# A change to a kernel

A Trainium2 kernel in Tile. Each change is traced through the code before it is run; then its result is given, and at the end why.

## The inputs

From the reference program:

~~~python
kernel_name = 'mk_adaln_ffn_d2_seqx_r4_058f0b'
~~~

The reference program's inputs, by name, type and shape:

~~~text
x: float32 [32, 64, 1024]
itok_B_0_7: int32 [32]
itok_B_78_3631: int32 [32]
L0_cond_W: float32 [1024, 1024]
L0_cond_Wr: float32 [8, 1024]
L0_cond_A: float32 [8, 16, 1024]
L0_cond_B: float32 [8, 1024, 16]
L0_ffn_Wq: float32 [64, 1024]
L0_ffn_Wr: float32 [48, 64]
L0_ffn_aux_keys: float32 [256, 64]
L0_ffn_aux_values: float32 [256, 1024]
L0_ffn_Wvd: float32 [64, 1024]
L0_ffn_Wvu: float32 [1024, 64]
L0_ffn_Wu1: float32 [256, 1024]
L0_ffn_bu1: float32 [256]
L0_ffn_Wu2: float32 [1, 256]
L0_ffn_bu2: float32 [1]
L0_ffn_gate_w1: float32 []
L0_ffn_gate_bias: float32 []
L0_ffn_log_rel: float32 [256]
L1_cond_log_dt: float32 [64]
L1_cond_C: float32 [64, 64, 2]
L1_cond_log_A_real: float32 [64, 64]
L1_cond_A_imag: float32 [64, 64]
L1_cond_D: float32 [64]
L1_ffn_c1_w: float32 [16, 1024]
L1_ffn_c2_w: float32 [3584, 16]
L1_ffn_w1: float32 [3584, 1024]
L1_ffn_w2t: float32 [3584, 1024]
~~~

## The kernel

This version passes the check below. Parts that the changes do not touch are left out, as marked.

~~~python
import dataclasses
import math
from contextlib import ExitStack
import numpy as np
import concourse.bass as bass
import concourse.tile as tile
from concourse import mybir
from concourse.bass import ds
from concourse._compat import with_exitstack
from concourse.masks import make_identity
F32 = mybir.dt.float32
F32R = mybir.dt.float32r
BF16 = mybir.dt.bfloat16
F16 = mybir.dt.float16
I32 = mybir.dt.int32
AF = mybir.ActivationFunctionType
ALU = mybir.AluOpType
AX = mybir.AxisListType
PE = mybir.EngineType.PE
DVE = mybir.EngineType.DVE
ACT = mybir.EngineType.Activation
PSUM = bass.MemoryType.PSUM
DRAM = bass.MemoryType.DRAM
P = 128
KT = 8
NCH = 4
CT = 512
NH = 64
NB = 32
KZ = 1152
KOFF = 127
RG = 4
NG = 7
BIG = 1.0e30
MARK = -3.0e38
MAGIC = 12582912.0
TWO_PI = 6.283185
INV2PI = 1.0 / (2.0 * math.pi)
def _bits12(v):
    m, e = math.frexp(v)
    return math.ldexp(round(m * 4096.0) / 4096.0, e)
C_H = _bits12(INV2PI)
C_M = _bits12(INV2PI - C_H)
C_L = INV2PI - C_H - C_M
# ... lines 45 to 47 left out
def _program(ctx: ExitStack, tc: tile.TileContext, a: dict, out: bass.AP):
    nc = tc.nc
    V, S, G, T, D = nc.vector, nc.scalar, nc.gpsimd, nc.tensor, nc.sync
    def f(ap):
        return ap.bitcast(F32)
    const = ctx.enter_context(tc.tile_pool(name="const", bufs=1))
    ps = ctx.enter_context(tc.tile_pool(name="ps", bufs=2, space=PSUM))
    dram = ctx.enter_context(tc.tile_pool(name="dram", bufs=1, space=DRAM))
    def psum(tag, name, bufs=2):
        return ps.tile([P, CT], F32, tag=tag, name=name, bufs=bufs)
    def split(src, hi, lo, lo_eng):
        S.copy(hi, src)
        lo_eng.tensor_tensor(out=lo, in0=src, in1=f(hi), op=ALU.subtract)
    XC = dram.tile([3, P, 8, KT, NH], F32, name="XC")
    Y = dram.tile([NCH - 1, KT, P, CT], F32, name="Y")
    KZS = dram.tile([NH, 2, KZ], F16, name="KZS")
    W1S = dram.tile([28, P, 2, KT * P], F16, name="W1S")
    W2S = dram.tile([NG, KT, P, 2, RG * P], F16, name="W2S")
    C2S = dram.tile([NG, P, CT], F32, name="C2S")
    sh = ctx.enter_context(tc.tile_pool(name="sh", bufs=2))
    dw = ctx.enter_context(tc.tile_pool(name="dw", bufs=2))
    def ytile(name, shape, dt):
        return dw.tile(shape, dt, tag="y", name=name)
    ident = const.tile([P, P], F32, name="ident")
    identr = const.tile([P, P], F32R, name="identr")
    lmask = const.tile([P, KT, NB], F32, name="lmask")
    perm = const.tile([1, NB], I32, name="perm")
    kc = const.tile([1, NCH], I32, name="kc")
    wn = const.tile([P, 60], F32, name="wn")
    xb = const.tile([P, 2], F32, name="xb")
    yn = const.tile([P, 16], F32, name="yn")
    up = const.tile([P, 8], F32, name="up")
    dn = const.tile([P, 8], F32, name="dn")
    fac = const.tile([P, NH], F32, name="fac")
    low = const.tile([P, 16, 64], F32, name="low")
    ga = const.tile([P, 16], F32, name="ga")
    zs = const.tile([P, 16], F32, name="zs")
    iK = const.tile([P, NH], F32, name="iK")
    ones = const.tile([P, P], F32, name="ones")
    expo = const.tile([P, NH], I32, name="expo")
    keep = const.tile([P, CT], BF16, name="keep")
    def t2k(tag, name, dt=F32, bufs=2):
        return sh.tile([P, CT], dt, tag=tag, name=name, bufs=bufs)
    def t1k(tag, name, bufs=2):
        return sh.tile([P, 256], F32, tag=tag, name=name, bufs=bufs)
    def ts(o, i, s1_, op0, s2_=None, op1=None):
        if op1 is None:
            V.tensor_scalar(out=o, in0=i, scalar1=s1_, scalar2=None, op0=op0)
        else:
            V.tensor_scalar(out=o, in0=i, scalar1=s1_, scalar2=s2_, op0=op0, op1=op1)
    def tt(o, x, y, op):
        V.tensor_tensor(out=o, in0=x, in1=y, op=op)
    def stt(o, x, s, y, op0, op1):
        V.scalar_tensor_tensor(out=o, in0=x, scalar=s, in1=y, op0=op0, op1=op1)
    def pow2(up, down, bound, n):
        ts(down, bound, 1.0e-30, ALU.max)
        e = down.bitcast(I32)
        tt(e, e, expo[:, :n], ALU.bitwise_and)
        ts(up.bitcast(I32), e, -1.0, ALU.mult, float((254 + 14) << 23), ALU.add)
        ts(e, e, float(14 << 23), ALU.subtract)
    def pmax(m, n, name):
        pt = psum("m", name)
        T.transpose(pt[0:n, 0:P], m, ident)
        mm = sh.tile([8, 1], F32, tag="mm", name="mm" + name)
        V.tensor_reduce(out=mm[0:n], in_=pt[0:n, 0:P], axis=AX.X, op=ALU.max)
        dg = sh.tile([8, 8], F32, tag="dg", name="dg" + name)
        ts(dg[0:n, 0:n], ident[0:n, 0:n], mm[0:n], ALU.mult)
        T.matmul(pt[:, P : P + n], ones[0:n, :], dg[0:n, 0:n], start=True, stop=True, skip_group_check=True)
        return pt[:, P : P + n]
    def root(o, i):
        ts(o.bitcast(I32), i.bitcast(I32), 0.5, ALU.mult, 532676608.0, ALU.add)
        ts(o, o, 1.02, ALU.mult)
    x1 = ctx.enter_context(tc.tile_pool(name="xp", bufs=1)).tile([P, NB, KT, NH], F32, name="x1")
    wt = x1[:, 0:16].rearrange("p s k h -> p (s k h)").bitcast(F16).rearrange("p (o i d) -> p o i d", i=2, d=KT * P)
    pa_ctx = ExitStack()
    kp = pa_ctx.enter_context(tc.tile_pool(name="kp", bufs=1))
    ac = pa_ctx.enter_context(tc.tile_pool(name="ac", bufs=1))
    aw = pa_ctx.enter_context(tc.tile_pool(name="aw", bufs=2))
    def load(pool, shape, src, name, tag=None, dt=F32, bufs=None):
        t = pool.tile(shape, dt, tag=tag or name, name=name, bufs=bufs)
        D.dma_start(t, src)
        return t
    def stage(shape, src, name, q=None):
        t = aw.tile([P, 1024], F32, tag="stg", name=name)
        n = math.prod(shape[1:])
        v = t[: shape[0], :n]
        if len(shape) == 3:
            v = v.rearrange("p (a b) -> p a b", b=shape[2])
        (q or D).dma_start(v, src)
        return v
# ... lines 138 to 140 left out
    si = ac.tile([NB, NB + 1], I32, name="si")
    G.iota(si[:, 0:NB], pattern=[[1, NB]], base=0, channel_multiplier=0)
    G.iota(si[:, NB : NB + 1], pattern=[[0, 1]], base=0, channel_multiplier=1)
    sf = ac.tile([NB, 4], F32, name="sf")
    lcol, gcol, bcol, rank = (sf[:, i : i + 1] for i in range(4))
    io = ac.tile([NB, NB], F32, name="io")
    lrow = ac.tile([NB, NB], F32, name="lrow")
    so = ac.tile([NB, NB], F32, name="so")
    sw = t2k("hf", "sw")[0:NB, 0:256].rearrange("b (i p) -> b i p", i=2)
    slot = ac.tile([NB, NB], F32, name="slot")
    lensf = ac.tile([P, NB], F32, name="lensf")
    li = ac.tile([P, KT], I32, name="li")
    lf = ac.tile([P, KT], F32, name="lf")
    kq_ = ac.tile([1, NCH, KT], F32, name="kq_")
    kf = ac.tile([1, NCH], F32, name="kf")
    ei = ac.tile([NB, 8], F32, name="ei")
    lbias = ac.tile([P, 16, 8], F32, name="lbias")
# ... lines 158 to 176 left out
    def ktile_counts():
        V.tensor_copy(lf, li)
        tt(kq_, lensf[0:1, 0:NB:8].unsqueeze(2).to_broadcast([1, NCH, KT]), lf[0:1, :].unsqueeze(1).to_broadcast([1, NCH, KT]), ALU.is_gt)
        V.tensor_reduce(out=kf, in_=kq_, axis=AX.X, op=ALU.add)
        ts(kf, kf, -1.0, ALU.add, 0.0, ALU.max)
        V.tensor_copy(kc, kf)
    def prep_lang(c):
        pl = psum("m", f"plang{c}")
        for t in range(4):
            e = t2k("hf", f"le{c}_{t}")[0:NB, 0:128].rearrange("b (s h) -> b s h", h=NH)
            s0 = c * 8 + t * 2
            V.tensor_copy(e, slot[:, s0 : s0 + 2].unsqueeze(2).to_broadcast([NB, 2, NH]))
            T.matmul(pl[:, t * 8 : t * 8 + 8], e.rearrange("b s h -> b (s h)"), ei, start=True, stop=True, skip_group_check=True)
        V.tensor_copy(lbias[:, c * 4 : c * 4 + 4, :], pl[:, 0:32].rearrange("p (t e) -> p t e", e=8))
    awr = ac.tile([P, KT, 272], F16, name="awr")
    fs = ac.tile([P, 32], F32, name="fs")
    fu = ac.tile([P, 12], F32, name="fu")
    fd = ac.tile([P, 12], F32, name="fd")
    fo = ac.tile([P, 2, 9], F32, name="fo")
    uql = ac.tile([P, KT, 320], F32R, name="uql")
# ... lines 197 to 202 left out
    lrel, bu1, wu2 = (ac.tile([P, 256], F32, name=n) for n in ("lrel", "bu1", "wu2"))
    sc = const.tile([P, 6], F32, name="sc")
    s1 = const.tile([P, 16], F32, name="s1")
    s2 = const.tile([P, 16], F32, name="s2")
    le = const.tile([P, 16], F32, name="le")
# ... lines 208 to 213 left out
    def slot_reg(eng, s):
        return eng.value_load(perm[0:1, s : s + 1], min_val=0, max_val=NB - 1)
    def load_slots(n0, n1):
        for s in range(n0, n1):
            bslot[s] = slot_reg(D, s)
    def frob(cols, n, j, m1=None):
        pf = psum("m", f"pf{j}")
        T.matmul(pf[:, 0:n], ones, cols, start=True, stop=True)
        if m1 is None:
            m1 = sh.tile([P, 1], F32, tag="m1", name=f"mf{j}")
        if n > 1:
            V.tensor_reduce(out=m1, in_=pf[:, 0:n], axis=AX.X, op=ALU.add)
        root(m1, m1 if n > 1 else pf[:, 0:1])
        pow2(fu[:, j : j + 1], fd[:, j : j + 1], m1, 1)
    def sumsq_of(src, col, name):
        jk = aw.tile([P, 1024], BF16, tag="sq", name=f"jk{name}")
        n = math.prod(src.shape[1:])
        jk = jk[:, :n] if len(src.shape) == 2 else jk[:, :n].rearrange("p (a b) -> p a b", b=src.shape[2])
        S.activation(jk, src, AF.Square, accum_out=col)
    def combos(i, j0=0, j1=9):
        ts(fo[:, i, j0:j1], fd[:, j0:j1], fd[:, 9 + i : 10 + i], ALU.mult)
    def split16(hi, lo, src, j):
        u = fu[:, j : j + 1]
        S.activation(hi, src, AF.Copy, scale=u)
        stt(lo, src, u, f(hi) if hi.dtype == F32R else hi, ALU.mult, ALU.subtract)
    def load_x(c, j):
        m = (c * 2 + j + 1) % 3
        s0, i0 = (16, 4) if m == 0 else (24, 4 * (m - 1))
        x_ = xr[c, j] = x1[:, s0 : s0 + 8, i0 : i0 + 4, :]
        for s in range(8):
            eng, r = xslot.get(s + 8 * j, xslot[s]) if c == 0 else (D, bslot[c * 8 + s])
            ins = eng.dma_start(x_[:, s], a["xb"][ds(r, 1), :, 4 * j : 4 * j + 4].rearrange("o p k h -> (o p) k h"))
            if eng is D:
                last = ins
        return last
    def split_x(c, q):
        h = xk[c, q] = xhs[0]
        xhs.append(xhs.pop(0))
        for k in range(2):
            hi, lo = (h[:, i, k].rearrange("p (s h) -> p s h", h=NH) for i in range(2))
            split16(hi, lo, xr[c, q // 2][:, :, q % 2 * 2 + k], 9 + min(c, 1))
    xhs = [aw.tile([P, 2, 2, CT], F16, name=f"xh{i}", bufs=1) for i in range(3)]
    for s in (16, 20):
        xhs.append(x1[:, s : s + 4, 0:4, :].rearrange("p s k h -> p s (k h)").bitcast(F16).rearrange("p (i k) t -> p i k t", k=2))
    def load_w(o):
        if o < KT:
            w = wk[o] = kp.tile([P, 1024], F32, tag="s3" if o % 2 else "w3", name=f"wr{o}")
            D.dma_start(w, a["WT"][o])
    def norm_w(o):
        if o < KT:
            sumsq_of(wk[o], fs[:, o : o + 1], f"w{o}")
    def split_w(o):
        if o < KT:
            w = wk.pop(o)
            frob(fs[:, o : o + 1], 1, o)
            if o:
                combos(0, o, o + 1)
            split16(wt[:, o, 0], wt[:, o, 1], w, o)
            os_ = slice(o * P, (o + 1) * P)
            split16(bth[:, os_], btl[:, os_], bt[o // 4][:, o % 4 * P : (o % 4 + 1) * P], o)
        load_w(o + 2)
    def load_misc():
        for t, n in ((lrel, "lrel"), (bu1, "bu1"), (wu2, "Wu2")):
            D.dma_start(t, a[n])
        D.dma_start(sc[:, 0:3], a["sc"])
    def prep_uq():
        V.tensor_copy(uqh[:, :, 320:322], ones[:, 0:16].rearrange("p (k t) -> p k t", t=2))
        for k in range(0, KT, 3):
            n = min(3, KT - k)
            st = stage([P, n, 320], a["U1Q"][:, k : k + n, :], f"uq{k}")
            split(st, uqh[:, k : k + n, 0:320], uql[:, k : k + n, :], V)
    def prep_mask():
        lj = ac.tile([P, KT], I32, name="lj")
        G.iota(lj, pattern=[[P, KT]], base=0, channel_multiplier=1)
        lg_ = ac.tile([P, KT], F32, name="lg_")
        V.tensor_copy(lg_, lj)
        for i in range(KT):
            ts(lmask[:, i, :], lensf, lg_[:, i : i + 1], ALU.is_gt)
    def prep_memory():
        kw = stage([P, 432], a["kw"], "kw", S)
        keysT, wr2T, wr2d = kw[:, 0:256], kw[0:64, 256:304], kw[0:48, 304:432]
        mkt = aw.tile([P, 1024], F32, tag="stg", name="mkt")
# ... lines 296 to 309 left out
        def mm(st, k):
            for s in range(2):
                T.matmul(pv[:, s * 256 : s * 256 + 64], st[:, s * P : (s + 1) * P], st[:, 256:320], start=k == 0 and s == 0, stop=k == KT - 1 and s == 1, skip_group_check=True)
# ... lines 313 to 325 left out
    def pred_load(j):
        if j < NG:
            c2r[j] = t2k("hg", f"c2a{j}")
            D.dma_start(c2r[j], a["c2st"][:, j])
    def prep_pred(j):
        ra = c2r.pop(j)
        rb = t2k("hf", f"c2b{j}", F32R)
        S.copy(rb, ra)
        G.tensor_tensor(out=rb[64:128, :], in0=ra[64:128], in1=f(rb[64:128, :]), op=ALU.subtract)
        D.dma_start(C2S[j], f(rb))
        pred_load(j + 2)
# ... lines 337 to 340 left out
    def norm_load(j):
        if j < len(jobs):
            nst[j] = stage([P, 2, CT] if j < 16 else [P, 1024], jobs[j][0], f"wn{j}")
    def norm(j):
        if j < len(jobs):
            st = nst.pop(j)
            if jobs[j][2]:
                V.tensor_reduce(out=jobs[j][1], in_=st, axis=AX.X, op=ALU.max, apply_absolute_value=True)
            else:
                sumsq_of(st.rearrange("p b k -> p (b k)") if j < 16 else st, jobs[j][1], f"n{j}")
            norm_load(j + 2)
        if j == 15:
            frob(fs[:, 14:30], 16, 10, xb[:, 0:1])
    done = [0]
    def norms_to(n):
        for j in range(done[0], min(n, len(jobs))):
            norm(j)
        done[0] = max(done[0], n)
    b4 = const.tile([P, 4], F32, name="b4")
    def scales():
        m5 = const.tile([P, 5], F32, name="m5")
# ... lines 362 to 365 left out
        mw = const.tile([P, 5], F32, name="mw")
# ... lines 367 to 372 left out
    def scale_x():
        root(b4[:, 3:4], gt["s2"])
        tt(b4[:, 3:4], b4[:, 3:4], xb[:, 1:2], ALU.add)
        pow2(up[:, 3:4], dn[:, 3:4], b4[:, 3:4], 1)
        ts(fac, iK, dn[:, 3:4], ALU.mult)
    _knum = [0]
    def kt(shape, tag, dt=F32, bufs=1):
        _knum[0] += 1
        return kp.tile(shape, dt, tag=tag, name=f"{tag}_{_knum[0]}", bufs=bufs)
    def rnd(o, i):
        ts(o, i, MAGIC, ALU.add)
        ts(o, o, MAGIC, ALU.subtract)
# ... lines 385 to 409 left out
    def wrap(o, i):
        r = kt(list(i.shape), f"wr{i.shape[-1]}_{len(i.shape)}")
        rnd(r, i)
        tt(o, i, r, ALU.subtract)
# ... lines 414 to 430 left out
        are = kt([P, NH], "are")
# ... lines 432 to 468 left out
        sh = kt([P, NH], "sh")
        S.activation(sh, th, AF.Sin, scale=TWO_PI / 2)
# ... lines 471 to 537 left out
    HB = 8
    kq = []
    def gtt(o, x, y, op):
        G.tensor_tensor(out=o, in0=x, in1=y, op=op)
    def ktables(hb):
        hs = slice(hb * HB, (hb + 1) * HB)
        def bh(t, n):
            return t[:, hs].unsqueeze(1).unsqueeze(3).to_broadcast([P, n, HB, 32])
# ... lines 546 to 586 left out
    def kstore():
        tt(kd[:, :, 0], kd[:, :, 0], dpd, ALU.add)
        khl = kt([P, 1024], "s3")[:, 0:CT].bitcast(F16).rearrange("p (i g q) -> p i g q", i=2, q=32)
        S.copy(khl[:, 0], kd)
        tt(khl[:, 1], kd, khl[:, 0], ALU.subtract)
        for j in range(4):
            for i in range(2):
                d3 = bass.AP(tensor=KZS.tensor, offset=KZS.offset + j * 2 * KZ + i * KZ + KOFF, ap=[[32, 32], [8 * KZ, 16], [1, 32]])
                D.dma_start(d3, khl[j * 32 : (j + 1) * 32, i])
# ... lines 596 to 601 left out
    def base(c, o, q):
        if q == 0:
            pbs[c, o] = psum("b", f"pb{c}_{o}")
        pb, w = pbs[c, o], wt[:, o]
        for j in range(2):
            k = 2 * q + j
            ks = slice(k * P, (k + 1) * P)
            xh, xl = (xk[c, q][:, i, j] for i in range(2))
            T.matmul(pb, w[:, 0, ks], xh, start=k == 0, stop=False)
            T.matmul(pb, w[:, 0, ks], xl, start=False, stop=False)
            T.matmul(pb, w[:, 1, ks], xh, start=False, stop=False)
    pgs = {}
    def gates(c, ts_, ks):
        for t in ts_:
            if 0 in ks:
                pgs[t] = psum("m", f"pg{c}_{t}")
            for k in ks:
                for i in range(2):
                    T.matmul(pgs[t][:, :272], xk[c, k // 2][:, i, k % 2, t * P : (t + 1) * P], awr[:, k, :], start=k == 0 and i == 0, stop=k == KT - 1 and i == 1)
    def gates_out(c, ts_):
        if 0 in ts_:
            hgt[c] = aw.tile([P, 4, 136], F32, tag="gs", name=f"gs{c}", bufs=1)
        for t in ts_:
            d_ = fo[:, min(c, 1), 8:9]
            S.activation(hgt[c][:, t], pgs[t][:, 136:272], AF.Copy, scale=d_)
            stt(hgt[c][:, t], pgs[t][:, 0:136], d_, hgt[c][:, t], ALU.mult, ALU.add)
    def pick(c):
        def g8(name, n=8):
            return aw.tile([P, 4, n], F32, tag=name, name=f"{name}{c}", bufs=1)
# ... lines 631 to 648 left out
    def hgT(c):
        pt = psum("m", f"phg{c}")
        for t in range(4):
            T.transpose(pt[:, t * P : (t + 1) * P], hgt[c][:, t, 0:128], ident)
        hh, hl = yb_[:, 2560:3072], yb_[:, 3072:3584]
        split(pt, hh, hl, V)
        hgt[c] = hh, hl
    def lora(c, o):
        os_ = slice(o * P, (o + 1) * P)
        hh, hl = hgt[c]
        pb = pbs[c, o]
        T.matmul(pb, bth[:, os_], hh, start=False, stop=False)
        T.matmul(pb, bth[:, os_], hl, start=False, stop=False)
        T.matmul(pb, btl[:, os_], hh, start=False, stop=True)
    def evac(c, o):
        pb = pbs.pop((c, o))
        d_ = fo[:, min(c, 1), o : o + 1]
        ch = aw.tile([P, CT], F32R, tag="ch", name=f"ch{c}_{o}", bufs=1) if o % 2 else yb_[:, 3584:4096]
        cl = aw.tile([P, CT], F32R, tag="cl", name=f"cl{c}_{o}")
        S.activation(ch, pb, AF.Copy, scale=d_)
        stt(cl, pb, d_, f(ch), ALU.mult, ALU.subtract)
        if o == 0:
            accs[c] = aw.tile([P, CT], F32, tag="acc", name=f"acc{c}", bufs=1)
        sq = aw.tile([P, CT], F32, tag="sq", name=f"sq{c}_{o}") if o else accs[c]
# ... lines 673 to 681 left out
    def tokm(c, o):
        if o == 0:
            pts[c] = [psum(f"t{t}", f"pt{c}_{t}", 1) for t in range(4)]
        ch, cl = chl.pop((c, o))
        for t in range(4):
            tsl = slice(t * P, (t + 1) * P)
            pt = pts[c][t]
            T.matmul(pt[:, :322], ch[:, tsl], uqh[:, o, :], start=o == 0, stop=False)
            T.matmul(pt[:, :320], ch[:, tsl], uql[:, o, :], start=False, stop=False)
            T.matmul(pt[:, :322], cl[:, tsl], uqh[:, o, :], start=False, stop=o == KT - 1)
    def evac_q(c):
        prv[c]["q"] = t2k("rst", f"q{c}", F32R)
        for t in range(4):
            q = prv[c]["q"][:, t * P : (t + 1) * P]
            split(pts[c][t][:, 256:320], q[:, 0:64], q[:, 64:128], V)
            V.tensor_copy(s1[:, c * 4 + t : c * 4 + t + 1], pts[c][t][:, 320:321])
    def evac_u(c):
        prv[c] = {"u": []}
        for j in range(2):
            u = t2k("hg", f"u{c}_{j}").rearrange("p (t v) -> p t v", v=256)
            for t in range(2):
                tt(u[:, t], pts[c][2 * j + t][:, 0:256], bu1, ALU.add)
            S.activation(u, u, AF.Gelu_apprx_tanh)
            prv[c]["u"].append(u)
    def dot_u(c):
        for j, u in enumerate(prv[c]["u"]):
            i = c * 4 + 2 * j
            tt(u, u, wu2.unsqueeze(1).to_broadcast([P, 2, 256]), ALU.mult)
            V.tensor_reduce(out=le[:, i : i + 2], in_=u, axis=AX.X, op=ALU.add)
    def sumsq(c):
        p2 = psum("m", f"p2{c}")
        for t in range(4):
            T.matmul(p2[:, 2 * t : 2 * t + 2], accs[c][:, t * P : (t + 1) * P], ones[:, 0:2], start=True, stop=True)
        V.tensor_copy(s2[:, c * 4 : c * 4 + 4], p2[:, 0:8:2])
    def qT(c):
        pq = psum("m", f"pq{c}")
        for t in range(4):
            T.transpose(pq[:, t * P : (t + 1) * P].bitcast(F32R), prv[c]["q"][:, t * P : (t + 1) * P], identr)
        qt = t2k("c2", f"qt{c}", F32R)
        S.copy(qt, pq)
        prv[c]["qt"] = qt
    def scores(c, t):
        i = c * 4 + t
        qt = prv[c]["qt"]
        pp = psum("m", f"pp{i}")
        T.matmul(pp, qt[:, t * P : (t + 1) * P], mkh, start=True, stop=False)
        T.matmul(pp, qt[:, t * P : (t + 1) * P], mkl, start=False, stop=True)
        rs = t1k("eq", f"rs{i}")
        at = t1k("cn", f"at{i}")
        tt(rs, pp[:, 0:256], lrel, ALU.add)
        tt(at, pp[:, 256:512], lrel, ALU.add)
        mx = sh.tile([P, 8], F32, tag="bmx", name=f"mxs{i}")
        V.max(mx, rs)
        rp = t1k("mk", f"rps{i}", 3)
        V.match_replace(rp, mx, rs, MARK)
        tt(rp, rp, rs, ALU.is_equal)
        stt(at, rp, -BIG, at, ALU.mult, ALU.add)
        m1 = sh.tile([P, 1], F32, tag="m1", name=f"m1s{i}")
        V.tensor_reduce(out=m1, in_=at, axis=AX.X, op=ALU.max)
        ts(m1, m1, -1.0, ALU.mult)
        prv[c][t] = at, m1
    def weights(c, t):
        i = c * 4 + t
        at, m1 = prv[c][t]
        ew = prv[c][t] = t1k("sb", f"ew{i}")
        S.activation(ew, at, AF.Exp, bias=m1, scale=1.0, accum_out=zs[:, i : i + 1])
    def lowT(c, t):
        i = c * 4 + t
        pe = psum("m", f"pe{i}")
        for s in range(2):
            T.transpose(pe[:, s * P : (s + 1) * P], prv[c][t][:, s * P : (s + 1) * P], ident)
        ehl = t2k("hg", f"ehl{i}", F32R)
        split(pe[:, :256], ehl[:, 0:256], ehl[:, 256:512], V)
        prv[c][t] = ehl
    def lowmm(c, t):
        i = c * 4 + t
        ehl = prv[c].pop(t)
        pl = psum("m", f"pl{i}")
        n = 0
        for s in range(2):
            for e in (0, 256):
                T.matmul(pl[:, :256], ehl[:, e + s * P : e + (s + 1) * P], vvm[:, s, :], start=n == 0, stop=n == 3)
                n += 1
        t_ = sh.tile([P, 64], F32, tag="lt", name=f"lt{i}")
        S.copy(t_, pl[:, 64:128])
        tt(low[:, i, :], t_, pl[:, 0:64], ALU.add)
    gt = {}
    def gate_var():
        for n in ("mean", "var", "lv", "th", "uu"):
            gt[n] = const.tile([P, 16], F32, name=n)
        mean, var = gt["mean"], gt["var"]
        ts(mean, s1, 1.0 / 1024.0, ALU.mult)
        tt(mean, mean, mean, ALU.mult)
        stt(var, s2, 1.0 / 1024.0, mean, ALU.mult, ALU.subtract)
        ts(var, var, 0.0, ALU.max)
        S.activation(gt["lv"], var, AF.Ln, bias=1.0, scale=1.0)
    def gate_mean():
        tot = const.tile([P, 2], F32, name="tot")
        V.tensor_reduce(out=tot[:, 0:1], in_=gt["lv"], axis=AX.X, op=ALU.add)
        V.tensor_reduce(out=tot[:, 1:2], in_=s2, axis=AX.X, op=ALU.add)
        pm_ = psum("m", "ptot")
        T.matmul(pm_[:, 0:2], ones, tot, start=True, stop=True)
        gt["s2"] = const.tile([P, 1], F32, name="s2t")
        V.tensor_copy(gt["s2"], pm_[:, 1:2])
        ts(tot[:, 0:1], pm_[:, 0:1], 1.0 / 2048.0, ALU.mult, 1.0e-6, ALU.add)
        V.reciprocal(tot[:, 0:1], tot[:, 0:1])
        ts(gt["lv"], gt["lv"], tot[:, 0:1], ALU.mult, 0.5, ALU.mult)
    def gate_all():
        th, u = gt["th"], gt["uu"]
        S.activation(th, le, AF.Tanh, bias=sc[:, 3:4], scale=0.5)
        stt(u, th, 1.25, gt["lv"], ALU.mult, ALU.add)
        ts(u, u, 1.25, ALU.add, 0.0, ALU.max)
        ts(u, u, 5.0, ALU.min, 0.5, ALU.subtract)
        ts(u, u, 1.0 / 1.5, ALU.mult, 0.0, ALU.max)
        ts(u, u, 1.0, ALU.min, sc[:, 1:2], ALU.mult)
        S.activation(th, u, AF.Tanh, bias=sc[:, 4:5], scale=0.5)
        ts(ga, th, 0.5, ALU.mult, 0.5, ALU.add)
        stt(ga, ga, 0.05, ga, ALU.is_ge, ALU.mult)
# ... lines 800 to 802 left out
    def tables():
        next(tabs, None)
    def blocks():
        if kq:
            kblocks(*kq.pop(0))
    def first():
        load_w(0)
        awf = [stage([P, 4, 136], a["AWr"][:, k : k + 4], f"awf{k}") for k in (0, 4)]
        for i, tag in enumerate(("rst", "c2")):
            bt.append(t2k(tag, f"bt{i}"))
            D.dma_start(bt[i], a["Bt"][:, i * CT : (i + 1) * CT])
        load_w(1)
        V.memset(ones, 1.0)
        sort()
        make_identity(nc, ident)
        G.iota(expo, pattern=[[0, NH]], base=0x7F800000, channel_multiplier=0)
        G.iota(li, pattern=[[P, KT]], base=0, channel_multiplier=0)
        for s in range(4):
            xslot[s] = (D, slot_reg(D, s))
            xslot[s + 4] = (S, slot_reg(S, s + 4))
            if s >= 2:
                xslot[s + 12] = (G, slot_reg(G, s + 4))
        for j in range(2):
            load_x(0, j)
        load_misc()
        norm_w(0)
        for i, t in enumerate(awf):
            sumsq_of(t.rearrange("p k r -> p (k r)"), fs[:, 8 + i : 9 + i], f"a{i}")
        split_w(0)
        frob(fs[:, 8:10], 2, 8)
        for i, t in enumerate(awf):
            split16(awr[:, 4 * i : 4 * i + 4, 0:136], awr[:, 4 * i : 4 * i + 4, 136:272], t, 8)
        for q in range(4):
            xq, col = xr[0, q // 2][:, q % 2 * 4 : q % 2 * 4 + 4].rearrange("p s k h -> p s (k h)"), fs[:, 10 + q : 11 + q]
            if q != 2:
                V.tensor_reduce(out=col, in_=xq, axis=AX.XY, op=ALU.max, apply_absolute_value=True)
                stt(col, col, 1024.0, col, ALU.mult, ALU.mult)
            else:
                sumsq_of(xq, col, f"x{q}")
        frob(fs[:, 10:14], 4, 9)
        combos(0, 8, 9)
        combos(0, 0, 1)
        next(mem)
        for q in range(4):
            split_x(0, q)
            base(0, 0, q)
            gates(0, (0, 1), (2 * q, 2 * q + 1))
        norm_w(1)
        gates_out(0, (0, 1))
        V.tensor_copy(identr, ident)
        prep_lang(0)
        gates(0, (2, 3), range(KT))
        gates_out(0, (2, 3))
        pick(0)
        ts(sc[:, 3:5], sc[:, 0:3:2], 0.5, ALU.mult)
        split_w(1)
        next(mem)
        next(mem)
        norm_w(2)
        split_w(2)
        norm_w(3)
        prep_uq()
        load_slots(0, 16)
        pred_load(0)
        pred_load(1)
    def begin(c):
        p = c - 1
        for q in range(4):
            base(c, 0, q)
        if kq:
            blocks()
        gates(c, range(2), range(KT))
        gates_out(c, range(2))
        gates(c, range(2, 4), range(KT))
        gates_out(c, range(2, 4))
        pick(c)
        tokm(p, 7)
        evac_u(p)
        evac_q(p)
        sumsq(p)
        qT(p)
    def early(n):
        if 1 <= n < KT:
            split_w(n + 2)
        if n == 1:
            next(mem)
        if n == 2:
            next(mem)
            norm_load(0)
            norm_load(1)
        if n == 6:
            combos(1)
        if 6 <= n < 30 and n % 3:
            next(tabs)
    def late(n):
        if 1 <= n < KT:
            norm_w(n + 3)
            prep_pred(n - 1)
        if n >= 6 and n < 30:
            next(tabs)
        if 1 <= n <= 4:
            next(kgen, None)
            next(kgen, None)
        if n == 2:
            for c in range(1, NCH):
                prep_lang(c)
            ktile_counts()
            V.memset(keep, 1.0)
            V.memset(keep.rearrange("p (n s) -> p n s", s=64)[:, :, 0:1], 0.0)
        if n == 3:
            prep_mask()
        if n == 28:
            scales()
        if n == 29:
            D.dma_start(x1[:, 0:8], XC[0])
        if n == 30:
            kstore()
    def some_norms(n, part):
        if 2 <= n <= 5:
            norms_to(math.ceil(16 * (n - 2 + part / 3) / 3.6))
        if n >= 7:
            norms_to(16 + math.ceil(58 * (n - 7 + (part + 1) / 3) / 21))
    with ExitStack():
        for c in range(NCH):
            p = c - 1
            for o in range(KT):
                n = c * KT + o
                if c + 1 < NCH and o in (3, 5):
                    if o == 3 and c:
                        load_slots((c + 1) * 8, (c + 2) * 8)
                    load_x(c + 1, o // 4)
                if o == 0:
                    if c:
                        begin(c)
                        early(n)
                    else:
                        first()
                else:
                    base(c, o, 0)
                    early(n)
                    some_norms(n, 0)
                    if o == 1:
                        if c:
                            dot_u(p)
                        base(c, o, 1)
                        hgT(c)
                    else:
                        if c and o >= 4:
                            lowmm(p, o - 4)
                        base(c, o, 1)
                        if c and 3 <= o <= 6:
                            lowT(p, o - 3)
                    if kq:
                        blocks()
                    base(c, o, 2)
                    some_norms(n, 1)
                    if c and 2 <= o <= 5:
                        scores(p, o - 2)
                    if o == 7 and c + 1 < NCH:
                        split_x(c + 1, 1)
                    base(c, o, 3)
                    if o == 7 and c + 1 < NCH:
                        split_x(c + 1, 2)
                    if o == 2:
                        tokm(c, 0)
                    if o >= 2:
                        tokm(c, o - 1)
                if o == 1:
                    lora(c, 0)
                    evac(c, 0)
                if o >= 1:
                    lora(c, o)
                    evac(c, o)
                if c and 2 <= o <= 5:
                    weights(p, o - 2)
                if c + 1 < NCH and o >= 6:
                    split_x(c + 1, 0 if o == 6 else 3)
                late(n)
                some_norms(n, 2)
        c = NCH - 1
        tokm(c, 7)
        evac_u(c)
        sumsq(c)
        evac_q(c)
        dot_u(c)
        gate_var()
        qT(c)
        gate_mean()
        gate_all()
        scores(c, 0)
        weights(c, 0)
        scale_x()
    pa_ctx.close()
    dc = ctx.enter_context(tc.tile_pool(name="dc", bufs=1, reuse_waits="tile"))
    c1 = dc.tile([P, 2, KT * P], F16, name="c1")
    toe = {}
    cv_ctx = ExitStack()
    cv = cv_ctx.enter_context(tc.tile_pool(name="cv", bufs=3, reuse_waits="tile"))
    y0 = cv.tile([P, KT, CT], F32, name="y0", bufs=1)
    wv = ytile("wv", [P, 2, KT * P], F32R)
    def residual(c):
        gz = sh.tile([P, 4], F32, tag="gz", name=f"gz{c}")
        tsl = slice(c * 4, (c + 1) * 4)
        V.reciprocal(gz, zs[:, tsl])
        tt(gz, gz, ga[:, tsl], ALU.mult)
        lg = t1k("sa", f"lg{c}").rearrange("p (t v) -> p t v", v=64)
        tt(lg, low[:, tsl, :], gz.unsqueeze(2).to_broadcast([P, 4, 64]), ALU.mult)
        lr = t2k("rst", f"lr{c}", F32R).rearrange("p (t v) -> p t v", v=P)
        split(lg, lr[:, :, 0:64], lr[:, :, 64:128], V)
        pq = psum("m", f"plo{c}")
        for t in range(4):
            T.transpose(pq[:, t * P : (t + 1) * P].bitcast(F32R), lr[:, t, :], identr)
        lt = t2k("c2", f"lowT{c}", F32R)
        S.copy(lt, pq)
        for o in range(KT):
            os_ = slice(o * P, (o + 1) * P)
            pd = psum("b" if o % 2 else f"t{o // 2}", f"pd{c}_{o}", 2 if o % 2 else 1)
            T.matmul(pd, wv[:, 0, os_], lt, start=True, stop=False)
            T.matmul(pd, wv[:, 1, os_], lt, start=False, stop=True)
            xv = x1[:, c * 8 : (c + 1) * 8, o, :]
            if o % 4 == 1:
                ds_ = t2k("hf", f"ds{c}_{o}")
                S.copy(ds_, pd)
                G.tensor_tensor(out=xv, in0=xv, in1=ds_.rearrange("p (s h) -> p s h", h=NH), op=ALU.add)
            else:
                tt(xv, xv, pd.rearrange("p (s h) -> p s h", h=NH), ALU.add)
    def load_toe(h):
        t_ = cv.tile([P, 2, 1024], F16, tag="toe", name=f"toe{h}", bufs=NT)
        D.dma_start(t_, bass.AP(tensor=KZS.tensor, offset=KZS.offset + h * 2 * KZ, ap=[[1, P], [KZ, 2], [1, 1024]]))
        toe[h] = t_
    ut = {}
    def make_u(h):
        u_ = ut[h] = cv.tile([P, 2, KT, NB], F16, tag="u", name=f"u{h}", bufs=4)
        src = x1[:, :, :, h].rearrange("p s i -> p i s")
        S.activation(u_[:, 0], src, AF.Copy, scale=up[:, 3:4])
        stt(u_[:, 1], src, up[:, 3:4], u_[:, 0], ALU.mult, ALU.subtract)
    ybt = {}
    def conv(h):
        t_, u_ = toe.pop(h), ut.pop(h)
        pc = psum(f"t{h % 4}", f"pc{h}", 1)
        p3 = pc[:, :256].rearrange("p (i b) -> p i b", b=NB)
        for d in range(8):
            ds_ = slice(d * P, (d + 1) * P)
            for w, i in ((0, 0), (0, 1), (1, 0)):
                T.matmul(p3[:, d:8, :], t_[:, w, ds_], u_[:, i, 0 : 8 - d, :], start=d == 0 and w == 0 and i == 0, stop=d == 7 and w == 1, skip_group_check=True)
        return pc
    def conv_out(h, pc):
        q, hh = divmod(h, 16)
        if hh == 0:
            ybt[q] = ytile(f"yb{q}", [P, KT, NCH, P], F32)
        yb = ybt[q]
        stt(
            yb[:, :, :, hh * 8 : hh * 8 + 8].rearrange("p i c s -> p (i c) s"),
            pc[:, :256].rearrange("p (n s) -> p n s", s=8),
            fac[:, h : h + 1],
            lmask.rearrange("p i (c s) -> p (i c) s", s=8),
            ALU.mult,
            ALU.mult,
        )
        if hh % 4 == 3:
            V.tensor_reduce(out=yn[:, q * 4 + hh // 4 : q * 4 + hh // 4 + 1], in_=yb[:, :, :, (hh - 3) * 8 : hh * 8 + 8].rearrange("p i c s -> p (i c) s"), axis=AX.XY, op=ALU.max, apply_absolute_value=True)
        if hh == 15:
            for c in range(1, NCH):
                G.dma_start(Y[c - 1, :, :, q * P : (q + 1) * P].rearrange("k p t -> p k t"), yb[:, :, c, :])
    def y_scale():
        m1 = sh.tile([P, 1], F32, tag="m1", name="myn")
        V.tensor_reduce(out=m1, in_=yn, axis=AX.X, op=ALU.max)
        pm = pmax(m1, 1, "pyn")
        pow2(up[:, 4:5], dn[:, 4:5], pm, 1)
        ts(dn[:, 5:6], dn[:, 0:1], dn[:, 1:2], ALU.mult)
        ts(dn[:, 5:6], dn[:, 5:6], dn[:, 4:5], ALU.mult, 2.0**20, ALU.mult)
    yt = {}
    def load_y(c, k):
        if k == 0:
            yt[c] = ytile(f"y{c}", [P, 2, KT, CT], F16)
        if c:
            st = dd.tile([P, CT], F32, tag="ys", name=f"ys{c}_{k}")
            D.dma_start(st, Y[c - 1, k])
        else:
            st = y0[:, k]
        S.activation(yt[c][:, 0, k], st, AF.Copy, scale=up[:, 4:5])
        stt(yt[c][:, 1, k], st, up[:, 4:5], yt[c][:, 0, k], ALU.mult, ALU.subtract)
    kreg = {}
    def ktiles(c, mm):
        for arm in tc.Switch({PE: kreg[c]}, KT):
            for k in range(1, arm + 1):
                for j in range(3):
                    mm(k, j, start=False, stop=False)
    def rstack(c):
        pr_ = psum("m", f"pr{c}")
        def mm(k, j, **kw):
            w, i = ((0, 0), (0, 1), (1, 0))[j]
            T.matmul(pr_, c1[:, w, k * P : (k + 1) * P], yt[c][:, i, k], **kw)
        mm(0, 0, start=True, stop=False)
        mm(0, 1, start=False, stop=False)
        if c:
            ktiles(c, mm)
        else:
            for k in range(1, KT):
                for j in range(3):
                    mm(k, j, start=False, stop=False)
        mm(0, 2, start=False, stop=True)
        return pr_
    def rsplit(c, pr_):
        s = t2k("rst", f"rst{c}", F32R)
        S.copy(s, pr_)
        for q in (1, 3):
            qs = slice(q * 32, (q + 1) * 32)
            tt(s[qs, :], pr_[qs, :], f(s[qs, :]), ALU.subtract)
        return s
    NT = 11
    with ExitStack():
        swv = cv.tile([P, KT * P], F32, tag="sc1", name="swv", bufs=1)
        D.dma_start(swv, a["WvuT"])
        for h in range(5):
            load_toe(h)
        D.dma_start(x1[:, 8:16], XC[1])
        D.dma_start(x1[:, 16:24, 0:4, :], XC[2, :, :, 0:4, :])
        for h in range(5, NT):
            load_toe(h)
        split(swv, wv[:, 0], wv[:, 1], G)
        sc1 = cv.tile([P, KT * P], F32, tag="sc1", name="sc1", bufs=1)
        D.dma_start(sc1, a["c1rep"])
        c = NCH - 1
        for t in range(1, 4):
            scores(c, t)
            weights(c, t)
        for t in range(4):
            lowT(c, t)
            lowmm(c, t)
        for i in range(NCH):
            residual(i)
    with tc.manual_schedule(engines={PE, DVE, ACT}):
        for h in range(2):
            make_u(h)
        S.activation(c1[:, 0], sc1, AF.Copy, scale=up[:, 2:3])
        stt(c1[:, 1], sc1, up[:, 2:3], c1[:, 0], ALU.mult, ALU.subtract)
        pc = None
        for h in range(NH):
            if h + 2 < NH:
                make_u(h + 2)
            if h + NT < NH:
                load_toe(h + NT)
            pn = conv(h)
            if h:
                conv_out(h - 1, pc)
            if h % 16 == 0 and h:
                q = h // 16 - 1
                S.copy(y0[:, :, q * P : (q + 1) * P], ybt[q][:, :, 0, :])
            pc = pn
        conv_out(NH - 1, pc)
        S.copy(y0[:, :, 3 * P : 4 * P], ybt[3][:, :, 0, :])
        y_scale()
        for k in range(KT):
            load_y(0, k)
    cv_ctx.close()
    dd = ctx.enter_context(tc.tile_pool(name="dd", bufs=2, reuse_waits="tile"))
    mT = {}
    c2t = {}
    def inter(c, g, s, t_=range(4)):
        for t in t_:
            if t == 0:
                c2t[c, g] = t2k("c2", f"c2_{c}_{g}", F32R)
                D.dma_start(f(c2t[c, g]), C2S[g])
                mT[c, g] = dd.tile([P, RG, CT], BF16, tag="mT", name=f"mT{c}_{g}")
            c2, m = c2t[c, g], mT[c, g]
            pi = psum("m", f"pi{c}_{g}_{t}")
            T.matmul(pi, s[:, t * P : (t + 1) * P], c2, start=True, stop=True)
            p3 = pi.rearrange("p (n s) -> p n s", s=64)
            mx = sh.tile([P, 8], F32, tag="bmx", name=f"bmx{c}_{g}_{t}")
            V.tensor_reduce(out=mx, in_=p3, axis=AX.X, op=ALU.max)
            eq = sh.tile([P, CT], BF16, tag="eq", name=f"eq{c}_{g}_{t}")
            V.tensor_tensor(out=eq.rearrange("p (n s) -> p n s", s=64), in0=p3, in1=mx.unsqueeze(2).to_broadcast([P, 8, 64]), op=ALU.is_equal)
            cn = sh.tile([P, CT], BF16, tag="cn", name=f"cn{c}_{g}_{t}")
            V.tensor_tensor_scan(out=cn, data0=keep, data1=eq, initial=0.0, op0=ALU.mult, op1=ALU.add)
            mk = sh.tile([P, CT], BF16, tag="mk", name=f"mk{c}_{g}_{t}", bufs=3)
            stt(mk, cn, 1.0, eq, ALU.is_equal, ALU.mult)
            D.dma_start_transpose(m[:, :, t * P : (t + 1) * P], mk)
    ht = {}
    def w16(c, shape, src, scr, sc_, tag, name, bufs):
        w = dd.tile(shape, F16, tag=tag, name=name, bufs=bufs)
        if c:
            D.dma_start(w, scr)
            return w
        st_ = dd.tile(shape[:1] + shape[2:], F32, tag="s" + tag, name="s" + name, bufs=2 if tag == "w1" else 4)
        D.dma_start(st_, src)
        S.activation(w[:, 0], st_, AF.Copy, scale=sc_)
        stt(w[:, 1], st_, sc_, w[:, 0], ALU.mult, ALU.subtract)
        G.dma_start(scr, w)
        return w
    w1t = {}
    w2t = {}
    def load_w1(c, rt):
        w1t[c, rt] = w16(c, [P, 2, KT * P], a["w1s"][rt], W1S[rt], up[:, 0:1], "w1", f"w1_{c}_{rt}", 3)
    def load_w2(c, g, o):
        w2t[c, g, o] = w16(c, [P, 2, RG * P], a["w2s"][g, o], W2S[g, o], up[:, 1:2], "w2", f"w2_{c}_{g}_{o}", 5)
    def d1(c, g, r):
        rt = g * RG + r
        w = w1t.pop((c, rt))
        pg = psum("b", f"pG{c}_{rt}")
        y_ = yt[c]
        def mm(k, j, **kw):
            w_, i = ((0, 0), (0, 1), (1, 0))[j]
            T.matmul(pg, w[:, w_, k * P : (k + 1) * P], y_[:, i, k], **kw)
        mm(0, 0, start=True, stop=False)
        mm(0, 1, start=False, stop=False)
        ktiles(c, mm)
        mm(0, 2, start=False, stop=True)
        hg_ = t2k("hg", f"hg{c}_{rt}")
        S.activation(hg_, pg, AF.Relu, scale=2.0**-20)
        return hg_
    def mask(c, g, r, hg_):
        rt = g * RG + r
        hf = t2k("hf", f"hf{c}_{rt}")
        tt(hf, hg_, mT[c, g][:, r, :], ALU.mult)
        h_ = dd.tile([P, 2, CT], F16, tag="h", name=f"h{c}_{rt}", bufs=8)
        S.copy(h_[:, 0], hf)
        G.tensor_tensor(out=h_[:, 1], in0=hf, in1=h_[:, 0], op=ALU.subtract)
        ht[c, rt] = h_
    def d2(c, g, o):
        w = w2t.pop((c, g, o))
        po = psum(f"t{o % 4}", f"po{c}_{g}_{o}", 1)
        n = 0
        for r in range(RG):
            h_ = ht[c, g * RG + r]
            rs = slice(r * P, (r + 1) * P)
            for w_, i in ((0, 0), (0, 1), (1, 0)):
                T.matmul(po, w[:, w_, rs], h_[:, i, :], start=n == 0, stop=n == 3 * RG - 1)
                n += 1
        x3 = x1[:, c * 8 : (c + 1) * 8, o, :].rearrange("p s h -> p h s")
        stt(x3, po.rearrange("p (h s) -> p h s", s=8), dn[:, 5:6], x3, ALU.mult, ALU.add)
    def store(c, o0, o1):
        for s in range(8):
            n = c * 8 + s
            dst = out[ds(bslot[n], 1), :, o0:o1].rearrange("b p i h -> (b p) i h")
            D.dma_start(dataclasses.replace(dst, dep_tracking_offset=(n * P * KT + o0) * NH), x1[:, n, o0:o1])
    for c in range(NCH):
        kreg[c] = nc.tensor.value_load(kc[0:1, c : c + 1], min_val=0, max_val=KT - 1)
    steps = [(c, g, r) for c in range(NCH) for g in range(NG) for r in range(RG)]
    def ahead1(n):
        if n < len(steps):
            c, g, r = steps[n]
            load_w1(c, g * RG + r)
    def ahead2(n):
        if RG <= n < len(steps) + RG:
            c, g, r = steps[n - RG]
            load_w2(c, g, 2 * r)
            load_w2(c, g, 2 * r + 1)
    with tc.manual_schedule(engines={PE, DVE, ACT}):
        rs_ = {0: rsplit(0, rstack(0))}
        inter(0, 0, rs_[0], (0, 1))
        ahead1(0)
        ahead1(1)
        for n in range(len(steps) + RG):
            if n + RG < len(steps):
                c, g, r = steps[n + RG]
                inter(c, g, rs_[c], (r,))
            ahead1(n + 2)
            ahead2(n + 1)
            if n < len(steps):
                c, g, r = steps[n]
                hg_ = d1(c, g, r)
                if n == 0:
                    inter(0, 0, rs_[0], (2, 3))
                mask(c, g, r, hg_)
                if c + 1 < NCH and g in (3, 4):
                    load_y(c + 1, (g - 3) * RG + r)
                if c + 1 < NCH and g == 5 and r == 1:
                    pr_ = rstack(c + 1)
                if c + 1 < NCH and g == 5 and r == 2:
                    rs_[c + 1] = rsplit(c + 1, pr_)
            if n >= RG:
                c, g, r = steps[n - RG]
                d2(c, g, 2 * r)
                d2(c, g, 2 * r + 1)
                if c == NCH - 1 and g == NG - 1 and r == 1:
                    store(c, 0, 4)
                if g == NG - 1 and r == 3:
                    store(c, 4 if c == NCH - 1 else 0, 8)
def _layout(i):
    def rep(v, n=P):
        return np.repeat(np.asarray(v).reshape(1, -1), n, axis=0)
    rev = np.arange(1024).reshape(8, P)[:, ::-1].reshape(-1)
    d = {}
    d["xb"] = i["x"].transpose(0, 2, 1)[:, rev].reshape(NB, KT, P, NH).transpose(0, 2, 1, 3)
    d["AWr"] = np.concatenate([i["L0_cond_A"].reshape(P, 1024), i["L0_cond_Wr"]], 0)[:, rev].T.reshape(8, P, 136).transpose(1, 0, 2)
    d["WT"] = i["L0_cond_W"][rev][:, rev].reshape(8, P, 8, P).transpose(0, 3, 2, 1).reshape(8, P, 1024)
    d["Bt"] = i["L0_cond_B"].transpose(0, 2, 1).reshape(P, 1024)[:, rev]
    d["langs"] = i["itok_B_0_7"].reshape(NB, 1)
    d["lenc"] = i["itok_B_78_3631"].reshape(NB, 1)
    d["lens"] = rep(i["itok_B_78_3631"], NB)
    d["w1n"] = i["L1_ffn_w1"].reshape(28, P, 1024)
    d["w2n"] = i["L1_ffn_w2t"].reshape(28, P, 1024)
    d["U1Q"] = np.concatenate([i["L0_ffn_Wu1"], i["L0_ffn_Wq"]], 0)[:, rev].T.reshape(8, P, 320).transpose(1, 0, 2)
    kw = np.zeros((P, 432), np.float32)
    kw[:, :256] = np.concatenate([i["L0_ffn_aux_keys"].T] * 2, 0)
    kw[:64, 256:304] = i["L0_ffn_Wr"].T
    kw[:48, 304:] = np.concatenate([i["L0_ffn_Wr"]] * 2, 1)
    d["kw"] = kw
    d["avw"] = np.concatenate([i["L0_ffn_aux_values"], i["L0_ffn_Wvd"]], 0).T.reshape(8, P, 320).transpose(1, 0, 2)
    d["WvuT"] = np.concatenate([i["L0_ffn_Wvu"][rev].T] * 2, 0)
    d["lrel"] = rep(i["L0_ffn_log_rel"])
    d["bu1"] = rep(i["L0_ffn_bu1"])
    d["Wu2"] = rep(i["L0_ffn_Wu2"])
    d["sc"] = rep(np.stack([i["L0_ffn_bu2"].reshape(()), i["L0_ffn_gate_w1"].reshape(()), i["L0_ffn_gate_bias"].reshape(())]))
    d["ldt"] = rep(i["L1_cond_log_dt"])
    for n, m in (("lAr", "log_A_real"), ("Aim", "A_imag")):
        d[n] = np.concatenate([i["L1_cond_" + m].T] * 2, 0)
    for n, j in (("C0", 0), ("C1", 1)):
        d[n] = np.concatenate([i["L1_cond_C"][:, :, j].T] * 2, 0)
    dp = np.zeros((4, 32, 16), np.float32)
    dp[:, 0, :] = i["L1_cond_D"].reshape(16, 4).T
    d["Dp"] = dp.reshape(P, 16)
    d["Drep"] = rep(i["L1_cond_D"])
    c1 = np.zeros((1024, 4, 32), np.float32)
    c1[:, :, :16] = i["L1_ffn_c1_w"].T[:, None, :]
    d["c1rep"] = c1.reshape(8, P, P).transpose(1, 0, 2).reshape(P, KT * P)
    c2 = np.zeros((4, 32, 3584), np.float32)
    c2[:, :16, :] = i["L1_ffn_c2_w"].T[None]
    d["c2st"] = c2.reshape(P, NG, CT)
    d["w1s"] = i["L1_ffn_w1"].reshape(28, P, 8, P).transpose(0, 3, 2, 1).reshape(28, P, 1024)
    d["w2s"] = i["L1_ffn_w2t"][:, rev].reshape(NG, RG, P, 8, P).transpose(0, 3, 2, 1, 4).reshape(NG, 8, P, RG * P)
    return {n: np.ascontiguousarray(v) for n, v in d.items()}, rev
def kernel(**inputs):
    import concourse.bacc as bacc
    from concourse.bass_utils import run_bass_kernel_spmd
    arrays, rev = _layout({n: np.asarray(v) for n, v in inputs.items()})
    nc = bacc.Bacc("TRN2", target_bir_lowering=False, num_devices=1)
    aps = {n: nc.dram_tensor(n, v.shape, mybir.dt.from_np(v.dtype), kind="ExternalInput").ap() for n, v in arrays.items()}
    out = nc.dram_tensor("out_0_dram", (NB, P, KT, NH), F32, kind="ExternalOutput").ap()
    with tile.TileContext(nc) as tc:
        _program(tc, aps, out)
# ... lines 1335 to 1340 left out
~~~

## The check

Each version is built for the chip and then run in the instruction-level simulator with its race detector on. The run must end, and the outputs must be finite and agree with the reference within bounds. A version can fail by a data race, a semaphore race, a deadlock, NaN or inf, wrong values, a read of memory that it has not written, or a refusal by the build. The simulator fills memory that was never written with NaN and refuses most reads of bytes that still belong to an earlier tile. Tile gives a tile its slot at its first write; tiles of one tag take their slots in the order in which the code first writes them, while other ready work may be reordered; a deadlock over slots is found when the kernel is built. The race detector takes semaphore waits and drains, with what follows from them, as order. Queue order serves between TensorE's matmuls and transposes, except in the row-tile case below; on another engine it does not order a compute instruction's write after an earlier compute instruction's read, whatever the distance. It also counts as data races, when nothing orders them, two engines on one PSUM bank and 32-partition quadrant, reads included; two matmuls from different row tiles of one tiling mode into one bank and quadrant; and two Pool instructions in which different Q7 cores both read or both write the same 16 partitions, the cores being counted from each operand's start partition. A wait on an engine's compute instruction covers its earlier compute instructions. Most reads of SBUF or PSUM bytes last written under another tensor's name are refused, padding included.

## Change 1, to the kernel above

~~~diff
--- before.py
+++ after.py
@@ -1012,7 +1012,7 @@
         pq = psum("m", f"plo{c}")
         for t in range(4):
             T.transpose(pq[:, t * P : (t + 1) * P].bitcast(F32R), lr[:, t, :], identr)
-        lt = t2k("c2", f"lowT{c}", F32R)
+        lt = t2k("hg", f"lowT{c}", F32R)
         S.copy(lt, pq)
         for o in range(KT):
             os_ = slice(o * P, (o + 1) * P)
@@ -1020,7 +1020,7 @@
             T.matmul(pd, wv[:, 0, os_], lt, start=True, stop=False)
             T.matmul(pd, wv[:, 1, os_], lt, start=False, stop=True)
             xv = x1[:, c * 8 : (c + 1) * 8, o, :]
-            if o % 4 == 1:
+            if o % 2 if c < NCH - 1 else o % 4 == 1:
                 ds_ = t2k("hf", f"ds{c}_{o}")
                 S.copy(ds_, pd)
                 G.tensor_tensor(out=xv, in0=xv, in1=ds_.rearrange("p (s h) -> p s h", h=NH), op=ALU.add)
@@ -1125,13 +1125,13 @@
         D.dma_start(sc1, a["c1rep"])
         c = NCH - 1
         for t in range(1, 4):
+            residual(t - 1)
             scores(c, t)
             weights(c, t)
         for t in range(4):
             lowT(c, t)
             lowmm(c, t)
-        for i in range(NCH):
-            residual(i)
+        residual(c)
     with tc.manual_schedule(engines={PE, DVE, ACT}):
         for h in range(2):
             make_u(h)
~~~

### Trace

1. The diff, hunk by hunk.
 - `lt` moves from tag "c2" to "hg". Both come from `t2k`, `[P, 512]` F32R, 2 slots.
 - The branch becomes `o % 2` for c = 0..2. GpSimd then adds o = 1, 3, 5, 7 through `ds_` (tag "hf", 2 slots). c = 3 keeps o = 1, 5.
 - `residual(0..2)` moves ahead of `scores(3,1..3)`, and `residual(c)` with c = 3 comes last. Tag "m" gets a new order.

2. Does "c2" still hold what scores need? `qt = t2k("c2", f"qt{c}", F32R)` for c = 3 is read by `scores(3,3)`. Had `lt` stayed in "c2", lowT1 or lowT2 would have needed qt3's slot before scores(3,3). With `lt` in "hg", qt3 keeps its slot. Closed.

3. Who holds "hg" beforehand? The last tiles are u3_0 and u3_1; `dot_u(c)` is their last reader and precedes `gate_var()`. New order: lowT0, lowT1, lowT2, ehl12..ehl15, lowT3.
 - lowT2 waits for lowT0, released by residual(0)'s sixteen `pd` matmuls.
 - ehl12 waits for lowT1, ehl13 for lowT2, ehl14 for ehl12 (`lowmm(3,0)`), and lowT3 for ehl14.
 - Each waits only on earlier code.

4. Can "sb" close a cycle? ew12 and ew13 hold both slots, and ew14 waits for ew12, read by `lowT(3,0)`, which is later code. That transpose needs pe12 in "m", and its copy needs ehl12 in "hg".
 - The order of "m" is plo0, pp13, plo1, pp14, plo2, pp15, pe12.
 - pp15 is freed by the `rs` and `at` adds. at15 ("cn") needs at13, freed by weights(3,1) into ew13, whose slot is free once `lowT(2,·)` has run.
 - m1s15 needs m1s13, freed by the same activation.
 - residual(0..2) read no ew tile of c = 3, so lowT1 is freed without ew14.
 - This section is outside `manual_schedule`, so lowT(3,0) may run ahead of the blocked activation. No cycle.

5. Could `wv` arrive too late? The `pd` matmuls need wv, which needs swv in pool cv, over space of the closed pools. `lrel` is in `ac` and is read up to scores(3,3). Suppose swv waits for lrel: then lowT0 and lowT1 stay held and plo2 stays in its bank awaiting lowT2.
 - pp15 can still take pp14's bank, because pp14 is freed by its adds.
 - So scores(3,3) finishes, lrel is freed, and swv, wv and pd follow.
 - Had swv or wv to wait for `vvm`, read by lowmm(3,·), a cycle would arise through ehl12. The definition of vvm is in left-out lines. The printed `yb_[:, 2560:3072]` onward shows a packed `yb_`, but where vvm lies is not shown.

6. Are the inputs of the early residuals complete?
 - `lowmm(p, o - 4)` runs at o = 4..7, so low[:, 0:12] is written in code before the c = 3 loop ends. `weights` fills zs[:, 0:12] likewise.
 - `gate_all()` writes all of ga before.
 - x1[:, 0:8] is loaded at n = 29; x1[:, 8:16] and x1[:, 16:24, 0:4] are loaded above the loop. x1[:, 16:24, 4:8] still holds `load_x(2,1)`, as m = 6 % 3 = 0.
 - residual(3) follows lowT and lowmm for t = 0..3, which fill zs and low 12..15. In that scope c is 3 (`c = NCH - 1`).

7. Is the added GpSimd work legal and ordered? For c = 0, o = 3: pd in "b" goes through `S.copy(ds_, pd)`, then `G.tensor_tensor` with xv and ds_ both in SBUF. The Trainium skill's PSUM page bars GpSimd from PSUM, and no operand there is in PSUM.
 - Every core handles its own 16 partitions, with all operands starting at partition 0, so no two cores share partitions.
 - DVE takes even o and Pool odd o, in disjoint columns of x1.
 - "hf" alternates; ds for o = 5 waits for the o = 1 add. `make_u` later reads x1 with Tile's waits.

8. PSUM and values. Tags m, b and t0..t3 make 2 + 2 + 4 = 8 banks, unchanged. The old t tiles pts[3] are read by evac_u and evac_q, both earlier code. The additions are the same fp32 sums on another engine. `lt` is written whole by `S.copy(lt, pq)` before the matmuls.

9. Weighing. No fault follows from the printed lines. The riskiest access is `lt` in "hg" between u3 and ehl12, with ew14 waiting behind it. It closes because residual(0..2) read only zs, low and ga of c < 3. What remains is the unseen placement of vvm, which would show as a deadlock at build. The forecast is that the version passes.

Verdict before the run: it passes the check (chance of passing: 84 in 100).

### Result

The version passed the check.

## Why change 1 passed

A near version deadlocked:

~~~text
DeadlockException: Deadlock detected!
Tile lowT1_4459 (needed by I-4460, InstTensorCopy from kernel.py::1016) is waiting for a slot of tag 'c2' of pool 'sh' (bufs=2); all of that tag's slots are held by lowT0_4386, qt3_4284.
Tile pp15_4574 (needed by I-4575, InstMatmult from kernel.py::727) is waiting for a slot of tag 'm' of pool 'ps' (bufs=2); all of that tag's slots are held by plo1_4454, plo2_4527.
Tile ew14_4517 (needed by I-4518, InstActivation from kernel.py::747) is waiting for a slot of tag 'sb' of pool 'sh' (bufs=2); all of that tag's slots are held by ew12_4321, ew13_4444.
[cut]
~~~

From that version to this one:

~~~diff
--- before.py
+++ after.py
@@ -1013,5 +1013,5 @@
         for t in range(4):
             T.transpose(pq[:, t * P : (t + 1) * P].bitcast(F32R), lr[:, t, :], identr)
-        lt = t2k("c2", f"lowT{c}", F32R)
+        lt = t2k("hg", f"lowT{c}", F32R)
         S.copy(lt, pq)
         for o in range(KT):
~~~

The easiest place to break was the wait chain in the order `residual(t - 1)`, `scores(c, t)`, `weights(c, t)`. `qt3` must stay live until `scores(3,3)`, whose matmuls into `pp15` read it last. With `lt` in tag "c2", the near version's lowT1 found both slots held by lowT0 and qt3.

One cycle in the message ties to the code. The copy `S.copy(lt, pq)` for lowT1 could not run, so plo1 kept its "m" slot and plo2 held the other. pp15 then had no bank, so scores(3,3) never released qt3. lowT0 also stayed live; likely its `pd` matmuls were waiting for `wv`, but the message is cut there. ew14 waited behind ew12 and ew13, whose `lowT` transposes come later and take "m" after pp15.

The line `lt = t2k("hg", f"lowT{c}", F32R)` breaks this. lowT0 and lowT1 can take the two "hg" slots, because the last earlier users, the `u` tiles of c = 3, end in `dot_u(c)`. plo1 is then copied out and pp15 can follow even if plo2 waits, so qt3 ends. The deciding rule, from the message and the code, is that a tile waits while every slot of its tag is held.

On a chip. No chip run of this version is shown, and a pass in the simulator leaves that open.

The trace in hindsight. The forecast was right. Step 2 decided it, naming lowT1 and qt3's slot; steps 3 to 5 showed that the chain through "hg", "m" and "sb" drains.

Step 9 is false in "residual(0..2) read only zs, low and ga of c < 3": `residual` also reads `wv`, `x1` and `identr`. Those reads are the same in the near version, which deadlocked, so they are not what closes the risk; the tag of `lt` is.

Step 5 rested on unprinted pool placement for the wait of swv and left the place of `vvm` open. The pass settles that no cycle arises through either, but not where they lie. Step 3's count holds: eight `o` values with two matmuls make sixteen. Step 6 is false in saying that lowT and lowmm fill zs: `weights(3,·)` writes zs 12..15 through `accum_out`, and only low comes from `lowmm`. Its conclusion stands, because all four `weights` calls also come before residual(3).

To carry over. When a block is moved ahead of work that still reads a tile, check every tag the block allocates against that tile's tag, and follow each held PSUM slot to the copy that frees it.
